# A change to a kernel

A Trainium2 kernel in Tile for eight cores. Each change is traced through the code before it is run; then its result is given, and at the end why.

## The inputs

From the reference program:

~~~python
kernel_name = 'mk_macaron_d1_jaxref_r8_68ff08'
_drawn_inputs = setup_float32
def setup_float32(seed: int=0):
    np.random.seed(seed)
    _w = jnp.asarray
    def _L0_attn_setup():
        import jax, jax.numpy as jnp
        import numpy as np
        D_MODEL = 128
        N_HEADS = 16
        D_K = D_MODEL // N_HEADS
        THETA = 10000.0
        def _rope(x, pos):
            half = D_K // 2
            inv_freq = THETA ** (-jnp.arange(0, half, dtype=jnp.float32) * 2.0 / D_K)
            ang = pos[:, None].astype(jnp.float32) * inv_freq[None, :]
            cos, sin = (jnp.cos(ang), jnp.sin(ang))
            x1, x2 = (x[..., 0::2], x[..., 1::2])
            r1 = x1 * cos - x2 * sin
            r2 = x1 * sin + x2 * cos
            out = jnp.stack([r1, r2], axis=-1).reshape(x.shape)
            return out
        key = jax.random.key(0)
        ks = jax.random.split(key, 5)
        b, s = (4, 256)
        sc = 1.0 / np.sqrt(D_MODEL)
        return {'x': jax.random.normal(ks[0], (b, s, D_MODEL), dtype=jnp.float32), 'Wq': jax.random.normal(ks[1], (D_MODEL, D_MODEL), dtype=jnp.float32) * sc, 'Wk': jax.random.normal(ks[2], (D_MODEL, D_MODEL), dtype=jnp.float32) * sc, 'Wv': jax.random.normal(ks[3], (D_MODEL, D_MODEL), dtype=jnp.float32) * sc, 'Wo': jax.random.normal(ks[4], (D_MODEL, D_MODEL), dtype=jnp.float32) * sc}
    _L0_attn_in = _L0_attn_setup()
    def _L0_ffn_setup():
        import jax, jax.numpy as jnp
        import numpy as np
        B, S, D, F, E = (4, 256, 128, 512, 8)
        LN_EPS = 1e-05
        key = jax.random.key(0)
        ks = jax.random.split(key, 6)
        sc = 0.02
        return {'x': jax.random.normal(ks[0], (B, S, D), dtype=jnp.float32), 'Wr': jax.random.normal(ks[1], (D, E), dtype=jnp.float32) * sc, 'br': jnp.zeros((E,), jnp.float32), 'ln_g': jnp.ones((D,), jnp.float32), 'ln_b': jnp.zeros((D,), jnp.float32), 'W1': jax.random.normal(ks[2], (E, D, F), dtype=jnp.float32) * sc, 'b1': jnp.zeros((E, F), jnp.float32), 'W2': jax.random.normal(ks[3], (E, F, D), dtype=jnp.float32) * sc, 'b2': jnp.zeros((E, D), jnp.float32)}
    _L0_ffn_in = _L0_ffn_setup()
    _d = {'L0_attn_x': _L0_attn_in['x'], 'L0_attn_Wq': _L0_attn_in['Wq'], 'L0_attn_Wk': _L0_attn_in['Wk'], 'L0_attn_Wv': _L0_attn_in['Wv'], 'L0_attn_Wo': _L0_attn_in['Wo'], 'L0_ffn_Wr': _L0_ffn_in['Wr'], 'L0_ffn_br': _L0_ffn_in['br'], 'L0_ffn_ln_g': _L0_ffn_in['ln_g'], 'L0_ffn_ln_b': _L0_ffn_in['ln_b'], 'L0_ffn_W1': _L0_ffn_in['W1'], 'L0_ffn_b1': _L0_ffn_in['b1'], 'L0_ffn_W2': _L0_ffn_in['W2'], 'L0_ffn_b2': _L0_ffn_in['b2']}
    _x0 = _d['L0_attn_x']
    _d['L0_attn_x'] = jax.random.normal(jax.random.fold_in(jax.random.key(0), 1), (4, 1024, 128), dtype=_x0.dtype)
    del _x0
    return _d
def setup_float32(seed=0):
    import zlib
    import numpy as np
    out = dict(_drawn_inputs(seed))
    spreads = {'L0_ffn_br': (0.0, 0.381),
     'L0_ffn_ln_g': (1.0, 0.6),
     'L0_ffn_ln_b': (0.0, 0.8),
     'L0_ffn_b1': (0.0, 0.8),
     'L0_ffn_b2': (0.0, 0.452)}
    factors = {'L0_ffn_Wr': 2.753, 'L0_ffn_W1': 4.869, 'L0_ffn_W2': 3.81}
    for name, (base, spread) in spreads.items():
        noise = np.random.default_rng([zlib.crc32(name.encode()), seed]).standard_normal(out[name].shape)
        drawn = base * np.exp(spread * noise) if base else spread * noise
        out[name] = jnp.asarray(drawn.astype(out[name].dtype))
    for name, factor in factors.items():
        out[name] = (out[name] * factor).astype(out[name].dtype)
    return out
def setup_inputs():
    return {k: jnp.asarray(v).astype(jnp.bfloat16) for k, v in setup_float32(0).items()}
~~~

## The kernel

This version passes the check below.

~~~python
import numpy as np
import ml_dtypes
import concourse.bass as bass
import concourse.tile as tile
from concourse import mybir
from concourse.replica_groups import get_cc_xor_peer_info
BF = mybir.dt.bfloat16
F32 = mybir.dt.float32
U32 = mybir.dt.uint32
A = mybir.AluOpType
F = mybir.ActivationFunctionType
POOL = mybir.EngineType.Pool
EPS = 1e-5
E = 8
SCALE = 1.0 / float(np.sqrt(8.0))
def input_shard_spec():
    return {"L0_attn_x": (("core_a", "core_b"), None, None)}
def _tables():
    ident = np.eye(128, dtype=np.float32)
    iota = np.tile(np.arange(8, dtype=np.float32)[None, :], (128, 1))
    cf = np.concatenate([ident, iota], axis=1)
    p = np.arange(128)
    m8 = (((p // 8) % 8)[:, None] == np.arange(8)[None, :]).astype(np.float32)
    m8 = np.repeat(m8[:, :, None], 64, axis=2).reshape(128, 512)
    cb = np.concatenate([ident, m8], axis=1).astype(ml_dtypes.bfloat16)
    sel = np.zeros((16, 8, 128), np.float32)
    for e in range(8):
        sel[e, e, :] = 1.0
    sel = sel.reshape(16, 1024).astype(ml_dtypes.bfloat16)
    inv = 10000.0 ** (-np.arange(4, dtype=np.float64) * 2.0 / 8.0)
    core = np.zeros((2, 128, 1088), np.float32)
    freq = inv[(p % 8) // 2]
    kk = np.arange(64)
    for c in range(2):
        pos = (np.arange(8)[:, None] * 128 + c * 64 + np.arange(64)[None, :]).reshape(-1)
        ang = freq[:, None] * pos[None, :]
        core[c, :, 0:512] = np.cos(ang)
        core[c, :, 512:1024] = np.sin(ang)
        core[c, 0:64, 1024:1088] = (kk[:, None] <= kk[None, :])
        core[c, 64:128, 1024:1088] = float(c)
    return cf, cb, sel, core.astype(ml_dtypes.bfloat16)
def _peer(arm, r_to):
    me = arm.logical
    tgt = me - me % 8 + r_to
    return get_cc_xor_peer_info(me, me ^ tgt, node_id_4=arm.node_id_4)
def kernel(tc, ins, outs):
    nc = tc.nc
    out = outs[0]
    x_in = ins["L0_attn_x"]
    cf_np, cb_np, sel_np, core_np = _tables()
    cf_d = nc.inline_tensor(cf_np, name="cf_tab")
    cb_d = nc.inline_tensor(cb_np, name="cb_tab")
    sel_d = nc.inline_tensor(sel_np, name="sel_tab")
    core_d = nc.inline_tensor(core_np, name="core_tab")
    with (
        tc.tile_pool(name="const", bufs=1) as cp,
        tc.tile_pool(name="work", bufs=2) as wp,
        tc.tile_pool(name="pp", bufs=12) as ppool,
        tc.tile_pool(name="psS", bufs=2, space=bass.MemoryType.PSUM) as psS,
        tc.tile_pool(name="psO", bufs=1, space=bass.MemoryType.PSUM) as psO,
        tc.tile_pool(name="psH", bufs=1, space=bass.MemoryType.PSUM) as psH,
        tc.tile_pool(name="psY", bufs=1, space=bass.MemoryType.PSUM) as psY,
        tc.tile_pool(name="psT", bufs=1, space=bass.MemoryType.PSUM) as psT,
    ):
        pid = nc.sync.partition_id()
        cpar = nc.sync.snap(pid % 2)
        xb = [cp.tile([128, 128], BF, name=f"xb{t}") for t in range(4)]
        xv = x_in[0, :, :].rearrange("(t h c j) d -> c h j t d", t=4, h=2, c=2)
        xall = cp.tile([128, 4, 128], BF, name="xall")
        for h in range(2):
            nc.sync.dma_start(out=xall[64 * h : 64 * h + 64, :, :], in_=xv[bass.ds(cpar, 1), h].rearrange("o j t d -> (o j) t d"))
        cf = cp.tile([128, 136], F32, name="cf")
        nc.scalar.dma_start(out=cf[:], in_=cf_d[:, :])
        wr_b = cp.tile([128, 8], BF, name="wr_b")
        nc.scalar.dma_start(out=wr_b[:], in_=ins["L0_ffn_Wr"][:, :])
        gb_b = cp.tile([128, 2], BF, name="gb_b")
        nc.gpsimd.dma_start(out=gb_b[:, 0:1], in_=ins["L0_ffn_ln_g"][:].rearrange("(p o) -> p o", o=1))
        nc.gpsimd.dma_start(out=gb_b[:, 1:2], in_=ins["L0_ffn_ln_b"][:].rearrange("(p o) -> p o", o=1))
        br_b = cp.tile([128, 8], BF, name="br_b")
        nc.gpsimd.dma_start(out=br_b[:], in_=ins["L0_ffn_br"][:].partition_broadcast(128))
        sel = cp.tile([16, 1024], BF, name="sel")
        nc.scalar.dma_start(out=sel[:], in_=sel_d[:, :])
        b1r = cp.tile([16, 512], BF, name="b1r")
        b2r = cp.tile([16, 128], BF, name="b2r")
        nc.vector.memset(b1r[:], 0.0)
        nc.vector.memset(b2r[:], 0.0)
        nc.gpsimd.dma_start(out=b1r[0:8, :], in_=ins["L0_ffn_b1"][:, :])
        nc.gpsimd.dma_start(out=b2r[8:16, :], in_=ins["L0_ffn_b2"][:, :])
        w1 = []
        w2 = []
        for q in range(4):
            a = cp.tile([128, 2, 512], BF, name=f"w1_{q}")
            nc.sync.dma_start(out=a[:], in_=ins["L0_ffn_W1"][2 * q : 2 * q + 2, :, :].rearrange("e d f -> d e f"))
            w1.append(a)
        w2t = [cp.tile([128, 4, 4, 128], BF, name=f"w2_{q}") for q in range(2)]
        cb = cp.tile([128, 640], BF, name="cb")
        nc.scalar.dma_start(out=cb[:], in_=cb_d[:, :])
        for q in range(4):
            nc.scalar.dma_start(
                out=w2t[q // 2][:, 2 * (q % 2) : 2 * (q % 2) + 2],
                in_=ins["L0_ffn_W2"][2 * q : 2 * q + 2, :, :].rearrange("e (p c) d -> p e c d", c=4),
            )
        wqkvo = cp.tile([128, 4, 128], BF, name="wqkvo")
        for i, nm in enumerate(("Wq", "Wk", "Wv", "Wo")):
            nc.sync.dma_start(out=wqkvo[:, i, :], in_=ins["L0_attn_" + nm][:, :])
        ct = cp.tile([128, 1088], BF, name="ct")
        nc.sync.dma_start(out=ct[:], in_=core_d[bass.ds(cpar, 1), :, :].rearrange("o p f -> (o p) f"))
        identf = cf[:, 0:128]
        iota8 = cf[:, 128:136]
        identb = cb[:, 0:128]
        m8 = cb[:, 128:640].rearrange("p (j q) -> p j q", j=8)
        cmask = ct[:, 1024:1088]
        wr = cp.tile([128, 8], F32, name="wr")
        nc.vector.tensor_copy(out=wr[:], in_=wr_b[:])
        gb = cp.tile([128, 2], F32, name="gb")
        nc.vector.tensor_copy(out=gb[:], in_=gb_b[:])
        br = cp.tile([128, 8], F32, name="br")
        nc.vector.tensor_copy(out=br[:], in_=br_b[:])
        nhalf = cp.tile([128, 2], F32, name="nhalf")
        nc.vector.memset(nhalf[:], -0.5)
        ln2 = cp.tile([128, 1], F32, name="ln2")
        nc.vector.memset(ln2[:], float(np.log(2.0)))
        QK = [cp.tile([128, 3, 128], BF, name=f"QK{t}") for t in range(4)]
        V = [cp.tile([128, 2, 16, 9], BF, name=f"V{t}") for t in range(4)]
        G = [cp.tile([128, 8, 128], BF, name=f"G{t}") for t in range(4)]
        x1 = [cp.tile([128, 128], F32, name=f"x1_{t}") for t in range(4)]
        x2 = [cp.tile([128, 128], F32, name=f"x2_{t}") for t in range(4)]
        for t in range(4):
            nc.gpsimd.memset(G[t][:, 1:8, :], 0.0)
            nc.gpsimd.memset(V[t][0:64, :, :, 8:9], 1.0)
        wT = cp.tile([128, 5, 128], BF, name="wT")
        woT = cp.tile([64, 2, 128], BF, name="woT")
        pw = psS.tile([128, 4, 128], BF, name="pw", tag="S")
        for i in range(3):
            nc.tensor.transpose(pw[:, i, :], wqkvo[:, i, :], identb)
        for i, dst in ((0, 0), (1, 1), (2, 4)):
            nc.scalar.copy(wT[:, dst, :], pw[:, i, :])
        for i in range(2):
            sv = pw[:, i, :].rearrange("p (i two) -> p i two", two=2)
            dv = wT[:, 2 + i, :].rearrange("p (i two) -> p i two", two=2)
            nc.scalar.mul(dv[:, :, 0], sv[:, :, 1], -1.0)
            nc.scalar.copy(dv[:, :, 1], sv[:, :, 0])
        pw2 = psS.tile([64, 2, 128], BF, name="pw2", tag="S")
        wop = cp.tile([128, 2, 64], BF, name="wop")
        wov = wqkvo[:, 3, :].rearrange("p (j two d) -> p two j d", two=2, d=8)
        for par in range(2):
            nc.scalar.copy(wop[:, par, :].rearrange("p (j d) -> p j d", d=8), wov[:, par])
            nc.tensor.transpose(pw2[:, par, :], wop[:, par, :], identb)
        nc.scalar.copy(woT[:], pw2[:])
        def layer_stats(xa):
            st = wp.tile([128, 6], F32, name="st")
            nc.vector.bn_stats(out=st[:], in_=xa)
            mv = wp.tile([128, 2], F32, name="mv")
            nc.vector.bn_aggr(out=mv[:], in_=st[:])
            return mv
        def moe(xa, dst_last, acc, pool_y, tag_y, relu_eng):
            mv = layer_stats(xa)
            ab = wp.tile([128, 2], F32, name="ab")
            nc.vector.tensor_scalar(out=ab[:, 0:1], in0=mv[:, 1:2], scalar1=1.0 + EPS, scalar2=EPS * EPS, op0=A.mult, op1=A.add)
            nc.vector.tensor_scalar(out=ab[:, 1:2], in0=mv[:, 1:2], scalar1=EPS, scalar2=None, op0=A.add)
            rr = wp.tile([128, 2], F32, name="rr")
            nc.gpsimd.tensor_tensor(out=rr[:], in0=ab[:], in1=nhalf[:], op=A.pow)
            z = wp.tile([128, 128], F32, name="z")
            nc.vector.tensor_scalar(out=z[:], in0=xa, scalar1=mv[:, 0:1], scalar2=rr[:, 0:1], op0=A.subtract, op1=A.mult)
            s = wp.tile([128, 1], F32, name="s")
            nc.vector.scalar_tensor_tensor(out=s[:], in0=rr[:, 1:2], scalar=ab[:, 0:1], in1=rr[:, 0:1], op0=A.mult, op1=A.mult)
            zps = psT.tile([128, 128], F32, name="zps", tag="t")
            nc.tensor.transpose(zps[:], z[:], identf)
            zT = wp.tile([128, 128], F32, name="zT")
            if relu_eng == "act":
                nc.scalar.copy(zT[:], zps[:])
            else:
                nc.vector.tensor_copy(out=zT[:], in_=zps[:])
            xnT = wp.tile([128, 128], BF, name="xnT")
            nc.vector.tensor_scalar(out=xnT[:], in0=zps[:], scalar1=gb[:, 0:1], scalar2=gb[:, 1:2], op0=A.mult, op1=A.add)
            lps = psT.tile([128, 8], F32, name="lps", tag="t")
            nc.tensor.matmul(lps[:], lhsT=zT[:], rhs=wr[:], start=True, stop=True)
            L = wp.tile([128, 8], F32, name="L")
            nc.vector.scalar_tensor_tensor(out=L[:], in0=lps[:], scalar=s[:], in1=br[:], op0=A.mult, op1=A.add)
            mx = wp.tile([128, 8], F32, name="mx")
            nc.vector.max(out=mx[:], in_=L[:])
            ix = wp.tile([128, 8], U32, name="ix")
            nc.vector.max_index(out=ix[:], in_max=mx[:], in_values=L[:])
            ex = wp.tile([128, 8], F32, name="ex")
            nc.vector.tensor_scalar(out=ex[:], in0=L[:], scalar1=mx[:, 0:1], scalar2=None, op0=A.subtract)
            ssum = wp.tile([128, 1], F32, name="ssum")
            ex2 = wp.tile([128, 8], F32, name="ex2")
            nc.scalar.activation(ex2[:], ex[:], F.Exp, bias=ln2[:], accum_out=ssum[:])
            rs = wp.tile([128, 1], F32, name="rs")
            nc.vector.reciprocal(out=rs[:], in_=ssum[:])
            oh = wp.tile([128, 16], F32, name="oh")
            ixf = wp.tile([128, 1], F32, name="ixf")
            nc.vector.tensor_copy(out=ixf[:], in_=ix[:, 0:1])
            nc.vector.tensor_scalar(out=oh[:, 0:8], in0=iota8, scalar1=ixf[:], scalar2=None, op0=A.is_equal)
            nc.vector.tensor_scalar(out=oh[:, 8:16], in0=oh[:, 0:8], scalar1=rs[:], scalar2=None, op0=A.mult)
            ops_ = psT.tile([16, 128], F32, name="ops", tag="t")
            nc.tensor.transpose(ops_[:], oh[:], identf)
            ohT = wp.tile([16, 128], BF, name="ohT")
            nc.vector.tensor_copy(out=ohT[:], in_=ops_[:])
            xm = wp.tile([128, 8, 128], BF, name="xm")
            for hf in range(2):
                mp = pool_y.tile([128, 4, 128], F32, name="mp", tag=tag_y)
                for e in range(4):
                    ee = hf * 4 + e
                    nc.tensor.matmul(mp[:, e, :], lhsT=sel[:, ee * 128 : ee * 128 + 128], rhs=ohT[:], start=True, stop=True)
                nc.vector.tensor_tensor(
                    out=xm[:, hf * 4 : hf * 4 + 4, :], in0=mp[:], in1=xnT[:].unsqueeze(1).to_broadcast([128, 4, 128]), op=A.mult
                )
            hp = psH.tile([128, 4, 128], F32, name="hp", tag="h")
            for c in range(4):
                nc.tensor.matmul(hp[:, c, :], lhsT=b1r[:, c::4], rhs=ohT[:], start=True, stop=False)
                for e in range(8):
                    nc.tensor.matmul(hp[:, c, :], lhsT=w1[e // 2][:, e % 2, c::4], rhs=xm[:, e, :], start=False, stop=(e == 7))
            hs = wp.tile([128, 4, 128], BF, name="hs")
            if relu_eng == "act":
                nc.scalar.activation(hs[:], hp[:], F.Relu)
            else:
                nc.vector.tensor_scalar(out=hs[:], in0=hp[:], scalar1=0.0, scalar2=None, op0=A.max)
            yb = psT.tile([128, 128], F32, name="yb", tag="t")
            nc.tensor.matmul(yb[:], lhsT=ohT[:], rhs=b2r[:], start=True, stop=True)
            nc.vector.tensor_tensor(out=acc[:], in0=yb[:], in1=xa, op=A.add)
            for hf in range(2):
                yp = pool_y.tile([128, 4, 128], F32, name="yp", tag=tag_y)
                for c in range(4):
                    nc.tensor.matmul(yp[:], lhsT=hs[:, c, :], rhs=w2t[hf][:, :, c, :], start=(c == 0), stop=(c == 3))
                for e in range(4):
                    ee = hf * 4 + e
                    o = dst_last if ee == 7 else acc[:]
                    nc.vector.scalar_tensor_tensor(out=o, in0=yp[:, e, :], scalar=oh[:, 8 + ee : 9 + ee], in1=acc[:], op0=A.mult, op1=A.add)
        def qkv(t):
            mv = layer_stats(x1[t][:])
            ab = wp.tile([128, 1], F32, name="ab2")
            nc.vector.tensor_scalar(out=ab[:], in0=mv[:, 1:2], scalar1=EPS, scalar2=None, op0=A.add)
            rr = wp.tile([128, 1], F32, name="rr2")
            nc.gpsimd.tensor_tensor(out=rr[:], in0=ab[:], in1=nhalf[:, 0:1], op=A.pow)
            xa = wp.tile([128, 128], BF, name="xa")
            nc.vector.tensor_scalar(out=xa[:], in0=x1[t][:], scalar1=mv[:, 0:1], scalar2=rr[:, 0:1], op0=A.subtract, op1=A.mult)
            xps = psT.tile([128, 128], BF, name="xps", tag="t")
            nc.tensor.transpose(xps[:], xa[:], identb)
            xaT = wp.tile([128, 128], BF, name="xaT")
            nc.vector.tensor_copy(out=xaT[:], in_=xps[:])
            qk = psH.tile([128, 4, 128], F32, name="qk", tag="h")
            for i in range(4):
                nc.tensor.matmul(qk[:, i, :], lhsT=wT[:, i, :], rhs=xaT[:], start=True, stop=True)
            t1 = wp.tile([128, 2, 128], F32, name="t1")
            t2 = wp.tile([128, 2, 128], F32, name="t2")
            cos = ct[:, t * 128 : t * 128 + 128].unsqueeze(1).to_broadcast([128, 2, 128])
            sin = ct[:, 512 + t * 128 : 640 + t * 128].unsqueeze(1).to_broadcast([128, 2, 128])
            nc.vector.tensor_tensor(out=t1[:], in0=qk[:, 0:2, :], in1=cos, op=A.mult)
            nc.vector.tensor_tensor(out=t2[:], in0=qk[:, 2:4, :], in1=sin, op=A.mult)
            nc.vector.tensor_tensor(out=QK[t][:, 0:2, :], in0=t1[:], in1=t2[:], op=A.add)
            vp = psT.tile([64, 2, 128], F32, name="vp", tag="t")
            for hb in range(2):
                nc.tensor.matmul(vp[:, hb, :], lhsT=xaT[:, 64 * hb : 64 * hb + 64], rhs=wT[:, 4, :], start=True, stop=True)
            nc.vector.tensor_copy(out=V[t][0:64, :, :, 0:8], in_=vp[:].rearrange("p s (h d) -> p s h d", d=8))
        def attention(s):
            t, hb = s // 2, s % 2
            bq = wp.tile([128, 8, 64], BF, name="bq")
            nc.vector.tensor_tensor(
                out=bq[:], in0=QK[t][:, 0, 64 * hb : 64 * hb + 64].unsqueeze(1).to_broadcast([128, 8, 64]), in1=m8, op=A.mult
            )
            P = {}
            for kt in [s] + list(range(s)):
                sp = psS.tile([128, 2, 512], F32, name="sp", tag="S")
                tk, hk = kt // 2, kt % 2
                for g in range(2):
                    for o in range(2):
                        nc.tensor.matmul(
                            sp[64 * o : 64 * o + 64, g, :],
                            lhsT=QK[tk][64 * g : 64 * g + 64, 1 + o, 64 * hk : 64 * hk + 64],
                            rhs=bq[64 * g : 64 * g + 64, :, :],
                            start=True,
                            stop=True,
                        )
                pt = ppool.tile([128, 16, 64], BF, name="pt")
                nc.scalar.activation(pt[:], sp[:].rearrange("p g f -> p (g f)"), F.Exp, scale=SCALE)
                if kt == s:
                    pm = ppool.tile([128, 16, 64], BF, name="pm", tag="pt")
                    nc.gpsimd.tensor_tensor(out=pm[:], in0=pt[:], in1=cmask.unsqueeze(1).to_broadcast([128, 16, 64]), op=A.mult)
                    pt = pm
                P[kt] = pt
            op = psO.tile([128, 8, 18], F32, name="op", tag="o")
            order = list(range(s)) + [s]
            for n, kt in enumerate(order):
                tk, hk = kt // 2, kt % 2
                for j in range(8):
                    nc.tensor.matmul(
                        op[:, j, :],
                        lhsT=P[kt][:, 2 * j : 2 * j + 2, :],
                        rhs=V[tk][:, hk, 2 * j : 2 * j + 2, :],
                        start=(n == 0 and j == 0),
                        stop=(n == len(order) - 1),
                        skip_group_check=True,
                    )
            at = wp.tile([128, 8, 8], BF, name="at")
            rz = wp.tile([128, 8], F32, name="rz")
            for par in range(2):
                ps_ = slice(64 * par, 64 * par + 64)
                nc.vector.reciprocal(out=rz[ps_, :], in_=op[ps_, :, 9 * par + 8])
                nc.vector.tensor_tensor(
                    out=at[ps_, :, :], in0=op[ps_, :, 9 * par : 9 * par + 8], in1=rz[ps_, :].unsqueeze(2).to_broadcast([64, 8, 8]), op=A.mult
                )
            aps = psT.tile([64, 128], BF, name="aps", tag="t")
            nc.tensor.transpose(aps[:], at[:].rearrange("p j d -> p (j d)"), identb)
            aT = wp.tile([64, 128], BF, name="aT")
            nc.vector.tensor_copy(out=aT[:], in_=aps[:])
            wps = psT.tile([128, 128], F32, name="wps", tag="t")
            hs_ = slice(64 * hb, 64 * hb + 64)
            for par in range(2):
                nc.tensor.matmul(wps[hs_, :], lhsT=aT[:, 64 * par : 64 * par + 64], rhs=woT[:, par, :], start=(par == 0), stop=(par == 1))
            nc.vector.tensor_tensor(out=x2[t][hs_, :], in0=wps[hs_, :], in1=x1[t][hs_, :], op=A.add)
        shared = [QK[t][:, 2, :] for t in range(4)] + [V[t][64:128] for t in range(4)] + [G[t][:, 1:8, :] for t in range(4)]
        with tc.collective(replica_groups=[list(range(8))], shared_outs=shared, sems=8) as cc:
            for t in range(4):
                moe(xall[:, t, :], x1[t][:], x1[t], psS, "S", "act")
                qkv(t)
                for arm in tc.SwitchCoreId([POOL], n=128):
                    pi = _peer(arm, (arm.logical % 8) ^ 1)
                    kw = dict(remote_sem=cc.sems[t], pid=pi.peer_pid, routing_id=pi.peer_routing_id, dma_engine_mask=pi.peer_dma_mask)
                    cc.remote_dma(QK[t][:, 2, :], QK[t][:, 1, :], **kw)
                    cc.remote_dma(V[t][64:128], V[t][0:64], **kw)
                cc.wait_inc(cc.sems[t], 32, acquire=[QK[t][:, 2, :], V[t][64:128]])
            for t in range(4):
                attention(2 * t)
                attention(2 * t + 1)
                moe(x2[t][:], G[t][:, 0, :], x2[t], psY, "y", "dve")
                for arm in tc.SwitchCoreId([POOL], n=128):
                    me = arm.logical % 8
                    if me == 0:
                        tot = 0
                        for r in range(1, 8):
                            a = get_cc_xor_peer_info(arm.logical + r, r, node_id_4=arm.node_id_4)
                            tot += bin(a.peer_dma_mask).count("1")
                        cc.wait_inc(cc.sems[4 + t], tot, acquire=[G[t][:, 1:8, :]])
                    else:
                        pi = _peer(arm, 0)
                        cc.remote_dma(
                            G[t][:, me, :], G[t][:, 0, :], remote_sem=cc.sems[4 + t],
                            pid=pi.peer_pid, routing_id=pi.peer_routing_id, dma_engine_mask=pi.peer_dma_mask,
                        )
                ov = out[:, :, :].rearrange("b (t h c j) d -> t h c j b d", t=4, h=2, c=2)
                for h in range(2):
                    for c in range(2):
                        nc.sync.dma_start(out=ov[t, h, c], in_=G[t][64 * h : 64 * h + 64, c::2, :])
~~~

## The check

Each version is built for the chip and then run in the instruction-level simulator with its race detector on. The run must end, and the outputs must be finite and agree with the reference within bounds. A version can fail by a data race, a semaphore race, a deadlock, NaN or inf, wrong values, a read of memory that it has not written, or a refusal by the build. The simulator fills memory that was never written with NaN and refuses most reads of bytes that still belong to an earlier tile. Tile gives a tile its slot at its first write; tiles of one tag take their slots in the order in which the code first writes them, while other ready work may be reordered; a deadlock over slots is found when the kernel is built.

## Change 1, to the kernel above

~~~diff
--- before.py
+++ after.py
@@ -12,13 +12,14 @@
 POOL = mybir.EngineType.Pool
 EPS = 1e-5
 E = 8
+NEG = -30000.0
 SCALE = 1.0 / float(np.sqrt(8.0))
 def input_shard_spec():
     return {"L0_attn_x": (("core_a", "core_b"), None, None)}
 def _tables():
     ident = np.eye(128, dtype=np.float32)
     iota = np.tile(np.arange(8, dtype=np.float32)[None, :], (128, 1))
-    cf = np.concatenate([ident, iota], axis=1)
+    cf = np.concatenate([ident, 8.0 - iota], axis=1)
     p = np.arange(128)
     m8 = (((p // 8) % 8)[:, None] == np.arange(8)[None, :]).astype(np.float32)
     m8 = np.repeat(m8[:, :, None], 64, axis=2).reshape(128, 512)
@@ -36,8 +37,8 @@
         ang = freq[:, None] * pos[None, :]
         core[c, :, 0:512] = np.cos(ang)
         core[c, :, 512:1024] = np.sin(ang)
-        core[c, 0:64, 1024:1088] = (kk[:, None] <= kk[None, :])
-        core[c, 64:128, 1024:1088] = float(c)
+        core[c, 0:64, 1024:1088] = np.where(kk[:, None] <= kk[None, :], 0.0, NEG)
+        core[c, 64:128, 1024:1088] = 0.0 if c else NEG
     return cf, cb, sel, core.astype(ml_dtypes.bfloat16)
 def _peer(arm, r_to):
     me = arm.logical
@@ -64,7 +65,6 @@
     ):
         pid = nc.sync.partition_id()
         cpar = nc.sync.snap(pid % 2)
-        xb = [cp.tile([128, 128], BF, name=f"xb{t}") for t in range(4)]
         xv = x_in[0, :, :].rearrange("(t h c j) d -> c h j t d", t=4, h=2, c=2)
         xall = cp.tile([128, 4, 128], BF, name="xall")
         for h in range(2):
@@ -106,7 +106,7 @@
         ct = cp.tile([128, 1088], BF, name="ct")
         nc.sync.dma_start(out=ct[:], in_=core_d[bass.ds(cpar, 1), :, :].rearrange("o p f -> (o p) f"))
         identf = cf[:, 0:128]
-        iota8 = cf[:, 128:136]
+        desc8 = cf[:, 128:136]
         identb = cb[:, 0:128]
         m8 = cb[:, 128:640].rearrange("p (j q) -> p j q", j=8)
         cmask = ct[:, 1024:1088]
@@ -116,7 +116,7 @@
         nc.vector.tensor_copy(out=gb[:], in_=gb_b[:])
         br = cp.tile([128, 8], F32, name="br")
         nc.vector.tensor_copy(out=br[:], in_=br_b[:])
-        nhalf = cp.tile([128, 2], F32, name="nhalf")
+        nhalf = cp.tile([128, 8], F32, name="nhalf")
         nc.vector.memset(nhalf[:], -0.5)
         ln2 = cp.tile([128, 1], F32, name="ln2")
         nc.vector.memset(ln2[:], float(np.log(2.0)))
@@ -147,88 +147,138 @@
             nc.scalar.copy(wop[:, par, :].rearrange("p (j d) -> p j d", d=8), wov[:, par])
             nc.tensor.transpose(pw2[:, par, :], wop[:, par, :], identb)
         nc.scalar.copy(woT[:], pw2[:])
-        def layer_stats(xa):
+        def banks(pool, tag, per, n, name):
+            got = []
+            while len(got) < n:
+                tl = pool.tile([128, per, 512], F32, name=name, tag=tag)
+                got += [tl[:, i, :] for i in range(per)]
+            return got[:n]
+        def moe(xs, nt, finish, bank, gp, evac):
+            N = nt * 128
+            ne = 4 // nt
+            mv = wp.tile([128, nt, 2], F32, name="mv", tag=f"mv{nt}")
+            for i in range(nt):
+                st = wp.tile([128, 6], F32, name="st")
+                nc.vector.bn_stats(out=st[:], in_=xs(i))
+                nc.vector.bn_aggr(out=mv[:, i, :], in_=st[:])
+            ab = wp.tile([128, 2, nt], F32, name="ab", tag=f"ab{nt}")
+            gp.tensor_scalar(out=ab[:, 0, :], in0=mv[:, :, 1], scalar1=1.0 + EPS, scalar2=EPS * EPS, op0=A.mult, op1=A.add)
+            gp.tensor_scalar(out=ab[:, 1, :], in0=mv[:, :, 1], scalar1=1.0, scalar2=EPS, op0=A.mult, op1=A.add)
+            rr = wp.tile([128, 2, nt], F32, name="rr", tag=f"rr{nt}")
+            nc.gpsimd.tensor_tensor(out=rr[:], in0=ab[:], in1=nhalf[:, 0 : 2 * nt].rearrange("p (a b) -> p a b", a=2), op=A.pow)
+            z = wp.tile([128, nt, 128], F32, name="z", tag=f"z{nt}")
+            zps = bank("t", 1)[0]
+            for i in range(nt):
+                nc.vector.tensor_scalar(
+                    out=z[:, i, :], in0=xs(i), scalar1=mv[:, i, 0:1], scalar2=rr[:, 0, i : i + 1], op0=A.subtract, op1=A.mult
+                )
+                nc.tensor.transpose(zps[:, i * 128 : i * 128 + 128], z[:, i, :], identf)
+            sA = wp.tile([128, nt], F32, name="sA", tag=f"sA{nt}")
+            gp.tensor_tensor(out=sA[:], in0=rr[:, 1, :], in1=ab[:, 0, :], op=A.mult)
+            sB = wp.tile([128, nt], F32, name="sB", tag=f"sB{nt}")
+            gp.tensor_tensor(out=sB[:], in0=sA[:], in1=rr[:, 0, :], op=A.mult)
+            zT = wp.tile([128, N], F32, name="zT", tag=f"zT{nt}")
+            evac(zT[:], zps[:, 0:N])
+            xnT = wp.tile([128, N], BF, name="xnT", tag=f"xnT{nt}")
+            nc.vector.tensor_scalar(out=xnT[:], in0=zps[:, 0:N], scalar1=gb[:, 0:1], scalar2=gb[:, 1:2], op0=A.mult, op1=A.add)
+            lps = bank("t", 1)[0][:, 0 : 8 * nt].rearrange("p (i e) -> p i e", e=8)
+            for i in range(nt):
+                nc.tensor.matmul(lps[:, i, :], lhsT=zT[:, i * 128 : i * 128 + 128], rhs=wr[:], start=True, stop=True)
+            small = lambda nm: wp.tile([128, nt, 8], F32, name=nm, tag=f"{nm}{nt}")
+            bc = lambda ap: ap.unsqueeze(2).to_broadcast([128, nt, 8])
+            L = small("L")
+            nc.vector.tensor_tensor(out=L[:], in0=lps, in1=bc(sB[:]), op=A.mult)
+            L2 = small("L2")
+            gp.tensor_tensor(out=L2[:], in0=L[:], in1=br[:].unsqueeze(1).to_broadcast([128, nt, 8]), op=A.add)
+            mx = wp.tile([128, nt], F32, name="mx", tag=f"mx{nt}")
+            nc.vector.reduce_max(out=mx[:], in_=L2[:], axis=mybir.AxisListType.X)
+            eq = small("eq")
+            gp.tensor_tensor(out=eq[:], in0=L2[:], in1=bc(mx[:]), op=A.is_equal)
+            val = small("val")
+            gp.tensor_tensor(out=val[:], in0=eq[:], in1=desc8.unsqueeze(1).to_broadcast([128, nt, 8]), op=A.mult)
+            m2 = wp.tile([128, nt], F32, name="m2", tag=f"m2{nt}")
+            nc.vector.reduce_max(out=m2[:], in_=val[:], axis=mybir.AxisListType.X)
+            ex = small("ex")
+            gp.tensor_tensor(out=ex[:], in0=L2[:], in1=bc(mx[:]), op=A.subtract)
+            ex2 = small("ex2")
+            nc.scalar.activation(ex2[:], ex[:], F.Exp, bias=ln2[:])
+            ssum = wp.tile([128, nt], F32, name="ssum", tag=f"ssum{nt}")
+            nc.vector.reduce_sum(out=ssum[:], in_=ex2[:], axis=mybir.AxisListType.X)
+            rs = wp.tile([128, nt], F32, name="rs", tag=f"rs{nt}")
+            nc.vector.reciprocal(out=rs[:], in_=ssum[:])
+            oh = wp.tile([128, nt, 16], F32, name="oh", tag=f"oh{nt}")
+            gp.tensor_tensor(out=oh[:, :, 0:8], in0=val[:], in1=bc(m2[:]), op=A.is_equal)
+            gp.tensor_tensor(out=oh[:, :, 8:16], in0=oh[:, :, 0:8], in1=bc(rs[:]), op=A.mult)
+            ops_ = bank("t", 1)[0]
+            for i in range(nt):
+                nc.tensor.transpose(ops_[0:16, i * 128 : i * 128 + 128], oh[:, i, :], identf)
+            ohT = wp.tile([16, N], BF, name="ohT", tag=f"ohT{nt}")
+            nc.vector.tensor_copy(out=ohT[:], in_=ops_[0:16, 0:N])
+            xm = wp.tile([128, 8, N], BF, name="xm", tag=f"xm{nt}", bufs=1 if nt > 1 else 2)
+            if nt == 4:
+                mk = wp.tile([128, 8, N], BF, name="mk", bufs=1)
+                for e2 in range(4):
+                    tl = psS.tile([128, 2, 512], F32, name="mp", tag="S")
+                    for k in range(2):
+                        e = 2 * e2 + k
+                        nc.tensor.matmul(tl[:, k, :], lhsT=sel[:, e * 128 : e * 128 + 128], rhs=ohT[:], start=True, stop=True)
+                    nc.scalar.copy(mk[:, 2 * e2 : 2 * e2 + 2, :], tl[:])
+                    nc.vector.tensor_tensor(
+                        out=xm[:, 2 * e2 : 2 * e2 + 2, :], in0=mk[:, 2 * e2 : 2 * e2 + 2, :],
+                        in1=xnT[:].unsqueeze(1).to_broadcast([128, 2, N]), op=A.mult,
+                    )
+            else:
+                for e0 in range(0, 8, ne):
+                    mp = bank("y", 1)[0].rearrange("p (e n) -> p e n", e=ne)
+                    for k in range(ne):
+                        e = e0 + k
+                        nc.tensor.matmul(mp[:, k, :], lhsT=sel[:, e * 128 : e * 128 + 128], rhs=ohT[:], start=True, stop=True)
+                    nc.vector.tensor_tensor(
+                        out=xm[:, e0 : e0 + ne, :], in0=mp, in1=xnT[:].unsqueeze(1).to_broadcast([128, ne, N]), op=A.mult
+                    )
+            hs = wp.tile([128, 4, N], BF, name="hs", tag=f"hs{nt}", bufs=1 if nt > 1 else 2)
+            if nt == 4:
+                for c2 in range(2):
+                    tl = psS.tile([128, 2, 512], F32, name="hp2", tag="S")
+                    for k in range(2):
+                        c = 2 * c2 + k
+                        nc.tensor.matmul(tl[:, k, :], lhsT=b1r[:, c::4], rhs=ohT[:], start=True, stop=False)
+                        for e in range(8):
+                            nc.tensor.matmul(tl[:, k, :], lhsT=w1[e // 2][:, e % 2, c::4], rhs=xm[:, e, :], start=False, stop=(e == 7))
+                        if k == 0:
+                            nc.scalar.activation(hs[:, c, :], tl[:, k, :], F.Relu)
+                        else:
+                            nc.vector.tensor_scalar(out=hs[:, c, :], in0=tl[:, k, :], scalar1=0.0, scalar2=None, op0=A.max)
+            else:
+                for c0 in range(0, 4, ne):
+                    hp = bank("h", 1)[0].rearrange("p (c n) -> p c n", c=ne)
+                    for k in range(ne):
+                        c = c0 + k
+                        nc.tensor.matmul(hp[:, k, :], lhsT=b1r[:, c::4], rhs=ohT[:], start=True, stop=False)
+                        for e in range(8):
+                            nc.tensor.matmul(hp[:, k, :], lhsT=w1[e // 2][:, e % 2, c::4], rhs=xm[:, e, :], start=False, stop=(e == 7))
+                    nc.vector.tensor_scalar(out=hs[:, c0 : c0 + ne, :], in0=hp, scalar1=0.0, scalar2=None, op0=A.max)
+            for i in range(nt):
+                sl = slice(i * 128, i * 128 + 128)
+                ysel = wp.tile([128, 8, 128], BF, name="ysel")
+                for hf in range(2):
+                    yp = bank("y", 1)[0]
+                    for c in range(4):
+                        nc.tensor.matmul(yp, lhsT=hs[:, c, sl], rhs=w2t[hf][:, :, c, :], start=(c == 0), stop=(c == 3))
+                    nc.vector.tensor_tensor(
+                        out=ysel[:, 4 * hf : 4 * hf + 4, :], in0=yp.rearrange("p (e d) -> p e d", e=4),
+                        in1=oh[:, i, 8 + 4 * hf : 12 + 4 * hf].unsqueeze(2).to_broadcast([128, 4, 128]), op=A.mult,
+                    )
+                yb = bank("t", 1)[0][:, 0:128]
+                nc.tensor.matmul(yb, lhsT=ohT[:, sl], rhs=b2r[:], start=True, stop=False)
+                for e in range(8):
+                    nc.tensor.matmul(yb, lhsT=identb, rhs=ysel[:, e, :], start=False, stop=(e == 7))
+                finish(i, yb)
+        def qkv(t):
             st = wp.tile([128, 6], F32, name="st")
-            nc.vector.bn_stats(out=st[:], in_=xa)
-            mv = wp.tile([128, 2], F32, name="mv")
+            nc.vector.bn_stats(out=st[:], in_=x1[t][:])
+            mv = wp.tile([128, 2], F32, name="mvq")
             nc.vector.bn_aggr(out=mv[:], in_=st[:])
-            return mv
-        def moe(xa, dst_last, acc, pool_y, tag_y, relu_eng):
-            mv = layer_stats(xa)
-            ab = wp.tile([128, 2], F32, name="ab")
-            nc.vector.tensor_scalar(out=ab[:, 0:1], in0=mv[:, 1:2], scalar1=1.0 + EPS, scalar2=EPS * EPS, op0=A.mult, op1=A.add)
-            nc.vector.tensor_scalar(out=ab[:, 1:2], in0=mv[:, 1:2], scalar1=EPS, scalar2=None, op0=A.add)
-            rr = wp.tile([128, 2], F32, name="rr")
-            nc.gpsimd.tensor_tensor(out=rr[:], in0=ab[:], in1=nhalf[:], op=A.pow)
-            z = wp.tile([128, 128], F32, name="z")
-            nc.vector.tensor_scalar(out=z[:], in0=xa, scalar1=mv[:, 0:1], scalar2=rr[:, 0:1], op0=A.subtract, op1=A.mult)
-            s = wp.tile([128, 1], F32, name="s")
-            nc.vector.scalar_tensor_tensor(out=s[:], in0=rr[:, 1:2], scalar=ab[:, 0:1], in1=rr[:, 0:1], op0=A.mult, op1=A.mult)
-            zps = psT.tile([128, 128], F32, name="zps", tag="t")
-            nc.tensor.transpose(zps[:], z[:], identf)
-            zT = wp.tile([128, 128], F32, name="zT")
-            if relu_eng == "act":
-                nc.scalar.copy(zT[:], zps[:])
-            else:
-                nc.vector.tensor_copy(out=zT[:], in_=zps[:])
-            xnT = wp.tile([128, 128], BF, name="xnT")
-            nc.vector.tensor_scalar(out=xnT[:], in0=zps[:], scalar1=gb[:, 0:1], scalar2=gb[:, 1:2], op0=A.mult, op1=A.add)
-            lps = psT.tile([128, 8], F32, name="lps", tag="t")
-            nc.tensor.matmul(lps[:], lhsT=zT[:], rhs=wr[:], start=True, stop=True)
-            L = wp.tile([128, 8], F32, name="L")
-            nc.vector.scalar_tensor_tensor(out=L[:], in0=lps[:], scalar=s[:], in1=br[:], op0=A.mult, op1=A.add)
-            mx = wp.tile([128, 8], F32, name="mx")
-            nc.vector.max(out=mx[:], in_=L[:])
-            ix = wp.tile([128, 8], U32, name="ix")
-            nc.vector.max_index(out=ix[:], in_max=mx[:], in_values=L[:])
-            ex = wp.tile([128, 8], F32, name="ex")
-            nc.vector.tensor_scalar(out=ex[:], in0=L[:], scalar1=mx[:, 0:1], scalar2=None, op0=A.subtract)
-            ssum = wp.tile([128, 1], F32, name="ssum")
-            ex2 = wp.tile([128, 8], F32, name="ex2")
-            nc.scalar.activation(ex2[:], ex[:], F.Exp, bias=ln2[:], accum_out=ssum[:])
-            rs = wp.tile([128, 1], F32, name="rs")
-            nc.vector.reciprocal(out=rs[:], in_=ssum[:])
-            oh = wp.tile([128, 16], F32, name="oh")
-            ixf = wp.tile([128, 1], F32, name="ixf")
-            nc.vector.tensor_copy(out=ixf[:], in_=ix[:, 0:1])
-            nc.vector.tensor_scalar(out=oh[:, 0:8], in0=iota8, scalar1=ixf[:], scalar2=None, op0=A.is_equal)
-            nc.vector.tensor_scalar(out=oh[:, 8:16], in0=oh[:, 0:8], scalar1=rs[:], scalar2=None, op0=A.mult)
-            ops_ = psT.tile([16, 128], F32, name="ops", tag="t")
-            nc.tensor.transpose(ops_[:], oh[:], identf)
-            ohT = wp.tile([16, 128], BF, name="ohT")
-            nc.vector.tensor_copy(out=ohT[:], in_=ops_[:])
-            xm = wp.tile([128, 8, 128], BF, name="xm")
-            for hf in range(2):
-                mp = pool_y.tile([128, 4, 128], F32, name="mp", tag=tag_y)
-                for e in range(4):
-                    ee = hf * 4 + e
-                    nc.tensor.matmul(mp[:, e, :], lhsT=sel[:, ee * 128 : ee * 128 + 128], rhs=ohT[:], start=True, stop=True)
-                nc.vector.tensor_tensor(
-                    out=xm[:, hf * 4 : hf * 4 + 4, :], in0=mp[:], in1=xnT[:].unsqueeze(1).to_broadcast([128, 4, 128]), op=A.mult
-                )
-            hp = psH.tile([128, 4, 128], F32, name="hp", tag="h")
-            for c in range(4):
-                nc.tensor.matmul(hp[:, c, :], lhsT=b1r[:, c::4], rhs=ohT[:], start=True, stop=False)
-                for e in range(8):
-                    nc.tensor.matmul(hp[:, c, :], lhsT=w1[e // 2][:, e % 2, c::4], rhs=xm[:, e, :], start=False, stop=(e == 7))
-            hs = wp.tile([128, 4, 128], BF, name="hs")
-            if relu_eng == "act":
-                nc.scalar.activation(hs[:], hp[:], F.Relu)
-            else:
-                nc.vector.tensor_scalar(out=hs[:], in0=hp[:], scalar1=0.0, scalar2=None, op0=A.max)
-            yb = psT.tile([128, 128], F32, name="yb", tag="t")
-            nc.tensor.matmul(yb[:], lhsT=ohT[:], rhs=b2r[:], start=True, stop=True)
-            nc.vector.tensor_tensor(out=acc[:], in0=yb[:], in1=xa, op=A.add)
-            for hf in range(2):
-                yp = pool_y.tile([128, 4, 128], F32, name="yp", tag=tag_y)
-                for c in range(4):
-                    nc.tensor.matmul(yp[:], lhsT=hs[:, c, :], rhs=w2t[hf][:, :, c, :], start=(c == 0), stop=(c == 3))
-                for e in range(4):
-                    ee = hf * 4 + e
-                    o = dst_last if ee == 7 else acc[:]
-                    nc.vector.scalar_tensor_tensor(out=o, in0=yp[:, e, :], scalar=oh[:, 8 + ee : 9 + ee], in1=acc[:], op0=A.mult, op1=A.add)
-        def qkv(t):
-            mv = layer_stats(x1[t][:])
             ab = wp.tile([128, 1], F32, name="ab2")
             nc.vector.tensor_scalar(out=ab[:], in0=mv[:, 1:2], scalar1=EPS, scalar2=None, op0=A.add)
             rr = wp.tile([128, 1], F32, name="rr2")
@@ -238,7 +288,7 @@
             xps = psT.tile([128, 128], BF, name="xps", tag="t")
             nc.tensor.transpose(xps[:], xa[:], identb)
             xaT = wp.tile([128, 128], BF, name="xaT")
-            nc.vector.tensor_copy(out=xaT[:], in_=xps[:])
+            nc.scalar.copy(xaT[:], xps[:])
             qk = psH.tile([128, 4, 128], F32, name="qk", tag="h")
             for i in range(4):
                 nc.tensor.matmul(qk[:, i, :], lhsT=wT[:, i, :], rhs=xaT[:], start=True, stop=True)
@@ -252,44 +302,42 @@
             vp = psT.tile([64, 2, 128], F32, name="vp", tag="t")
             for hb in range(2):
                 nc.tensor.matmul(vp[:, hb, :], lhsT=xaT[:, 64 * hb : 64 * hb + 64], rhs=wT[:, 4, :], start=True, stop=True)
-            nc.vector.tensor_copy(out=V[t][0:64, :, :, 0:8], in_=vp[:].rearrange("p s (h d) -> p s h d", d=8))
+            nc.scalar.copy(V[t][0:64, :, :, 0:8], vp[:].rearrange("p s (h d) -> p s h d", d=8))
         def attention(s):
             t, hb = s // 2, s % 2
             bq = wp.tile([128, 8, 64], BF, name="bq")
-            nc.vector.tensor_tensor(
+            beng = nc.vector if s < 2 else nc.gpsimd
+            beng.tensor_tensor(
                 out=bq[:], in0=QK[t][:, 0, 64 * hb : 64 * hb + 64].unsqueeze(1).to_broadcast([128, 8, 64]), in1=m8, op=A.mult
             )
-            P = {}
-            for kt in [s] + list(range(s)):
+            ob = psO.tile([128, 512], F32, name="ob", tag="o")
+            op = ob[:, 0:144].rearrange("p (j v) -> p j v", v=18)
+            for kt in range(s + 1):
                 sp = psS.tile([128, 2, 512], F32, name="sp", tag="S")
                 tk, hk = kt // 2, kt % 2
                 for g in range(2):
+                    if kt == s:
+                        nc.tensor.matmul(
+                            sp[:, g, :], lhsT=identb, rhs=cmask.unsqueeze(1).to_broadcast([128, 8, 64]), start=True, stop=False, skip_group_check=True
+                        )
                     for o in range(2):
                         nc.tensor.matmul(
                             sp[64 * o : 64 * o + 64, g, :],
                             lhsT=QK[tk][64 * g : 64 * g + 64, 1 + o, 64 * hk : 64 * hk + 64],
                             rhs=bq[64 * g : 64 * g + 64, :, :],
-                            start=True,
+                            start=(kt != s),
                             stop=True,
+                            skip_group_check=True,
                         )
                 pt = ppool.tile([128, 16, 64], BF, name="pt")
                 nc.scalar.activation(pt[:], sp[:].rearrange("p g f -> p (g f)"), F.Exp, scale=SCALE)
-                if kt == s:
-                    pm = ppool.tile([128, 16, 64], BF, name="pm", tag="pt")
-                    nc.gpsimd.tensor_tensor(out=pm[:], in0=pt[:], in1=cmask.unsqueeze(1).to_broadcast([128, 16, 64]), op=A.mult)
-                    pt = pm
-                P[kt] = pt
-            op = psO.tile([128, 8, 18], F32, name="op", tag="o")
-            order = list(range(s)) + [s]
-            for n, kt in enumerate(order):
-                tk, hk = kt // 2, kt % 2
                 for j in range(8):
                     nc.tensor.matmul(
                         op[:, j, :],
-                        lhsT=P[kt][:, 2 * j : 2 * j + 2, :],
+                        lhsT=pt[:, 2 * j : 2 * j + 2, :],
                         rhs=V[tk][:, hk, 2 * j : 2 * j + 2, :],
-                        start=(n == 0 and j == 0),
-                        stop=(n == len(order) - 1),
+                        start=(kt == 0 and j == 0),
+                        stop=(kt == s),
                         skip_group_check=True,
                     )
             at = wp.tile([128, 8, 8], BF, name="at")
@@ -300,19 +348,45 @@
                 nc.vector.tensor_tensor(
                     out=at[ps_, :, :], in0=op[ps_, :, 9 * par : 9 * par + 8], in1=rz[ps_, :].unsqueeze(2).to_broadcast([64, 8, 8]), op=A.mult
                 )
-            aps = psT.tile([64, 128], BF, name="aps", tag="t")
-            nc.tensor.transpose(aps[:], at[:].rearrange("p j d -> p (j d)"), identb)
+            aps = ob[0:64, 144:208].bitcast(BF)
+            nc.tensor.transpose(aps, at[:].rearrange("p j d -> p (j d)"), identb)
             aT = wp.tile([64, 128], BF, name="aT")
-            nc.vector.tensor_copy(out=aT[:], in_=aps[:])
-            wps = psT.tile([128, 128], F32, name="wps", tag="t")
+            nc.vector.tensor_copy(out=aT[:], in_=aps)
+            wps = ob[:, 208:336]
             hs_ = slice(64 * hb, 64 * hb + 64)
             for par in range(2):
                 nc.tensor.matmul(wps[hs_, :], lhsT=aT[:, 64 * par : 64 * par + 64], rhs=woT[:, par, :], start=(par == 0), stop=(par == 1))
             nc.vector.tensor_tensor(out=x2[t][hs_, :], in0=wps[hs_, :], in1=x1[t][hs_, :], op=A.add)
+        pools = {"t": psT, "h": psH, "y": psY}
+        def bank(tag, n):
+            return banks(pools[tag], tag, 1, n, "bk" + tag)
+        def copy_act(o, i):
+            nc.scalar.copy(o, i)
+        def copy_dve(o, i):
+            nc.vector.tensor_copy(out=o, in_=i)
+        def gather(t):
+            for arm in tc.SwitchCoreId([POOL], n=128):
+                me = arm.logical % 8
+                if me == 0:
+                    tot = 0
+                    for r in range(1, 8):
+                        a = get_cc_xor_peer_info(arm.logical + r, r, node_id_4=arm.node_id_4)
+                        tot += bin(a.peer_dma_mask).count("1")
+                    cc.wait_inc(cc.sems[4 + t], tot, acquire=[G[t][:, 1:8, :]])
+                else:
+                    pi = _peer(arm, 0)
+                    cc.remote_dma(
+                        G[t][:, me, :], G[t][:, 0, :], remote_sem=cc.sems[4 + t],
+                        pid=pi.peer_pid, routing_id=pi.peer_routing_id, dma_engine_mask=pi.peer_dma_mask,
+                    )
+            ov = out[:, :, :].rearrange("b (t h c j) d -> t h c j b d", t=4, h=2, c=2)
+            for h in range(2):
+                for c in range(2):
+                    nc.sync.dma_start(out=ov[t, h, c], in_=G[t][64 * h : 64 * h + 64, c::2, :])
         shared = [QK[t][:, 2, :] for t in range(4)] + [V[t][64:128] for t in range(4)] + [G[t][:, 1:8, :] for t in range(4)]
         with tc.collective(replica_groups=[list(range(8))], shared_outs=shared, sems=8) as cc:
-            for t in range(4):
-                moe(xall[:, t, :], x1[t][:], x1[t], psS, "S", "act")
+            def fin1(t, ps):
+                nc.vector.tensor_tensor(out=x1[t][:], in0=ps, in1=xall[:, t, :], op=A.add)
                 qkv(t)
                 for arm in tc.SwitchCoreId([POOL], n=128):
                     pi = _peer(arm, (arm.logical % 8) ^ 1)
@@ -320,25 +394,19 @@
                     cc.remote_dma(QK[t][:, 2, :], QK[t][:, 1, :], **kw)
                     cc.remote_dma(V[t][64:128], V[t][0:64], **kw)
                 cc.wait_inc(cc.sems[t], 32, acquire=[QK[t][:, 2, :], V[t][64:128]])
-            for t in range(4):
-                attention(2 * t)
-                attention(2 * t + 1)
-                moe(x2[t][:], G[t][:, 0, :], x2[t], psY, "y", "dve")
-                for arm in tc.SwitchCoreId([POOL], n=128):
-                    me = arm.logical % 8
-                    if me == 0:
-                        tot = 0
-                        for r in range(1, 8):
-                            a = get_cc_xor_peer_info(arm.logical + r, r, node_id_4=arm.node_id_4)
-                            tot += bin(a.peer_dma_mask).count("1")
-                        cc.wait_inc(cc.sems[4 + t], tot, acquire=[G[t][:, 1:8, :]])
-                    else:
-                        pi = _peer(arm, 0)
-                        cc.remote_dma(
-                            G[t][:, me, :], G[t][:, 0, :], remote_sem=cc.sems[4 + t],
-                            pid=pi.peer_pid, routing_id=pi.peer_routing_id, dma_engine_mask=pi.peer_dma_mask,
-                        )
-                ov = out[:, :, :].rearrange("b (t h c j) d -> t h c j b d", t=4, h=2, c=2)
-                for h in range(2):
-                    for c in range(2):
-                        nc.sync.dma_start(out=ov[t, h, c], in_=G[t][64 * h : 64 * h + 64, c::2, :])
+            moe(lambda i: xall[:, i, :], 4, fin1, bank, nc.vector, copy_act)
+            def moe2(t):
+                def fin2(i, ps):
+                    nc.vector.tensor_tensor(out=G[t][:, 0, :], in0=ps, in1=x2[t][:], op=A.add)
+                moe(lambda i: x2[t][:], 1, fin2, bank, nc.gpsimd, copy_dve)
+                gather(t)
+            for s in range(4):
+                attention(s)
+            moe2(0)
+            attention(4)
+            attention(5)
+            moe2(1)
+            attention(6)
+            attention(7)
+            moe2(2)
+            moe2(3)
~~~

### Trace

1. The hunks, in order.
   - Tables: `iota` becomes `8.0 - iota`. The mask in `core` becomes additive, 0 or `NEG`.
   - `xb` is removed, and `nhalf` grows to 8 columns.
   - `banks` and the new `moe` take `nt` tiles at once, with tags suffixed by `nt`. PSUM comes from tags "t", "y", "h" and "S".
   - `qkv`: two evacuations move to ScalarE.
   - `attention`: `bq` moves to Pool for s >= 2, the mask is a matmul into `sp`, and `op`, `aps` and `wps` share the one bank of `ob`.
   - `gather` is split out, `fin1` and `fin2` are callbacks, and the outer loop is reordered.

2. PSUM space. `psS` has 2 slots of `[128, 2, 512]` F32, which is 4 banks. `psO`, `psH`, `psY` and `psT` take one each, so the total is 8 of 8. `banks(..., per=1, ...)` asks for 2 KiB, one bank. SBUF grows by `xm4` 8 KiB, `mk` 8 KiB, `hs4` 4 KiB and a few 2 KiB tiles doubled; `pp` holds 12 x 2 KiB. This is far below 208 KiB.

3. Do the single "t" slots deadlock? With nt=4, first writes run `zps`, `lps`, `ops_`, `yb`(0). `finish(0, yb)` then adds it into `x1[0]` before `qkv(0)` writes `xps` and `vp`, and `yb`(1) follows. Each tile's last reader depends on nothing later in the tag. Tag "y" holds `yp`, read by the `ysel` multiply before the next. Tag "S" in nt=4 holds four `mp` and two `hp2` tiles over two slots, each drained by ACT or DVE. No cycle appears. `ob` also has one slot: it is first written at kt=0, and its last reader is the `x2` add.

4. Statistics. `ab[:, 0, :]` is var(1+eps)+eps², and `ab[:, 1, :]` is var+eps. `rr` is their power -0.5; `nhalf[:, 0 : 2 * nt]` viewed as `[128, 2, nt]` fills all 8 columns at nt=4 and is written by the memset. `sB = rr1 * ab0 * rr0` is the old `s`. Columns and meaning agree.

5. Does the top-1 selection change? `eq` marks maxima, and `val = eq * desc8` with values 8 down to 1. `m2` is the largest, so the lowest tied index wins, and `oh = (val == m2)` has a single 1. Non-maxima have val 0 and m2 >= 1. `ex2` is 2·exp, its sum comes from `reduce_sum` in F32, and `rs` keeps the half factor. Equal results.

6. Engines at nt=1, where `gp` is Pool. Its operands include `mv`, `ab`, `rr`, `sA`, `L`, `L2`, `br`, `val`, `oh`: all SBUF. The PSUM read `in0=lps` stays on `nc.vector`, as do both multiplies on `yp` and `mp`. GpSimd has no PSUM access according to the Trainium skill's page on PSUM, and none is asked of it. `bq` on Pool reads `QK` and `m8`, also SBUF.

7. Expert input at nt=4. `tl[:, k, :]` gets 512 columns, one bank per k. `mk` holds exact 0 or 1 in bf16. For e2=0 experts 0 and 1 are written, for e2=3 experts 6 and 7, so all 8 rows of `xm` exist. `hp2`: each k is a full group of 1+8 matmuls in its own bank. ACT reads bank k=0 while PE writes k=1; those are different banks. At nt=1, `ne` is 4 and `hp` has four column groups, each closed before the next `start=True`, so clearing the bank's bits harms no open sum.

8. Output. `yp` sums c=0..3, and `ysel` is gate times `yp` rounded to bf16. `yb` begins with the bias matmul (K=16, start) and adds 8 identity matmuls (K=128), stop at e=7. Only one expert is nonzero per token, so the new error is one bf16 rounding of the MoE term; the final G is bf16 anyway. The residual is added from `xall` or `x2` in F32. Mixed K inside a group already occurs with `b1r` then `w1`.

9. Is the mask matmul sound? For kt=s and g: `identb` × mask writes 128 partitions × 512 columns with `start=True`, setting all the bits. Then o=0 writes partitions 0-63 and o=1 partitions 64-127 with `start=False`, so both add. For kt<s each o starts in its own two quadrants. The mask has keys on partitions and queries on columns, matching `sp`. NEG times 0.354 is about -10600, and exp gives 0; key 0 of the own half is always unmasked, so `rz` has a positive denominator.

10. Row tiles: can the mask matmul collide with the g=1 matmul, which occupies rows 64-127? The Trainium skill's page on PSUM warns about different row tiles of one tiling mode in one bank. Here the mask spans all 128 rows and overlaps rows 64-127, so the two cannot occupy disjoint row groups. The TensorE page adds that MATMULs start and complete in order. g=0 and g=1 write separate banks. No collision follows.

11. The shared `ob` bank. `op` is columns 0-143, `aps` 144-207 (64 words = 128 bf16), `wps` 208-335: 336 of 512. At s=0, kt=0, j=0 clears the bank, and j=1..7 find clear bits and overwrite. At s=7, kt=1..7 accumulate. Does the transpose, which clears the bank's bits, destroy an open sum? It reads `at`, whose two halves need every `op` column read by DVE, so all groups are closed. `wps` par=0 needs `aT`, so `aps` has been read. Its par=1 adds on the same rows `hs_`, and only `hs_` is read. The transpose's unit step and even length place each element correctly. The dtype in and out is bf16.

12. Reads before writes. `x2[0]` gets both halves from attention 0 and 1 before `moe2(0)`; likewise 4,5 before `moe2(2)`? Correction: t = s//2, so `moe2(1)` needs s=2,3, which ran before `moe2(0)`. `moe2(2)` needs 4,5 and `moe2(3)` needs 6,7; all are earlier. `G[t][:, 0, :]` is written in `fin2` before `gather(t)`.

13. Semaphores. `cc.sems[t]` wait 32 and `cc.sems[4 + t]` keep their one sender set and one wait each. Core 0's Pool wait in `gather(0)` precedes Pool's `bq` for s=4. Peers reach their send without anything further from core 0, since all four exchanges were issued in `fin1`.

14. Removed code: `pm` and its Pool multiply go together, and `pt` feeds the PV matmuls directly. `iota8`, `xb` and `ix` have no remaining reader.

15. Weighing: no step ends in a fault. The riskiest access is the transpose into the bank that holds `op`, closed by `in0=op[ps_, :, 9 * par : 9 * par + 8]` feeding `at` first. The accumulating mask is next, closed by `start=(kt != s)`. The remainder of risk is in builder acceptance of forms such as `.bitcast(BF)` and `bufs=1` on a tile, which the printed lines do not decide. The forecast is a pass.

Verdict before the run: it passes the check (chance of passing: 80 in 100).

### Result

The version was refused by the build.

~~~text
AssertionError: tensor_tensor on nc.gpsimd: is_equal with in0 dt.float32, in1 dt.float32 and out dt.float32 has no Pool-engine datapath: with a floating-point out the Pool engine runs only pow, or add, subtract and mult on floating-point inputs (neuron-cc: NCC_IBIR766 "the Pool engine only supports pow/add/subtract/mult for float TensorTensor", or NCC_IXCG966 / NCC_IXCG083 when in0 is a 32- or 64-bit integer); use nc.vector.tensor_tensor
~~~

## Trying a fix

The message refuses a `tensor_tensor` on `nc.gpsimd` whose op is `is_equal` and whose three dtypes are float32; a floating-point out leaves Pool only pow, add, subtract and mult. In `moe`, `gp` is `nc.vector` for nt=4, but `moe2` passes `nc.gpsimd` with nt=1. The change's line `gp.tensor_tensor(out=eq[:], ...)` then compares `L2` with `mx`, all F32, and is the first such compare traced. The line that writes `oh[:, :, 0:8]` compares `val` with `m2` on the same engine and would be refused next. As `tensor_tensor`, both compares must run on VectorE, as the message advises. Changing the argument of `moe2` would also do, but would take the permitted mult, add and subtract work off Pool, which the change placed there.

~~~diff
--- before.py
+++ after.py
@@ -194,5 +194,5 @@
             nc.vector.reduce_max(out=mx[:], in_=L2[:], axis=mybir.AxisListType.X)
             eq = small("eq")
-            gp.tensor_tensor(out=eq[:], in0=L2[:], in1=bc(mx[:]), op=A.is_equal)
+            nc.vector.tensor_tensor(out=eq[:], in0=L2[:], in1=bc(mx[:]), op=A.is_equal)
             val = small("val")
             gp.tensor_tensor(out=val[:], in0=eq[:], in1=desc8.unsqueeze(1).to_broadcast([128, nt, 8]), op=A.mult)
@@ -208,5 +208,5 @@
             nc.vector.reciprocal(out=rs[:], in_=ssum[:])
             oh = wp.tile([128, nt, 16], F32, name="oh", tag=f"oh{nt}")
-            gp.tensor_tensor(out=oh[:, :, 0:8], in0=val[:], in1=bc(m2[:]), op=A.is_equal)
+            nc.vector.tensor_tensor(out=oh[:, :, 0:8], in0=val[:], in1=bc(m2[:]), op=A.is_equal)
             gp.tensor_tensor(out=oh[:, :, 8:16], in0=oh[:, :, 0:8], in1=bc(rs[:]), op=A.mult)
             ops_ = bank("t", 1)[0]
~~~

Both compares now run on VectorE for either nt. The remaining Pool tensor_tensor ops are pow, mult, add and subtract on floating-point SBUF operands. Values, tiles and space totals stay the same, and Tile orders the added crossings between Pool and VectorE. The early refusal could hide a later one, of the Pool `tensor_scalar`, the bitcast transpose in `ob` or the mask matmul sharing a bank with half-height matmuls. A pass is still the likelier result. Chance of passing: 77 in 100.

The patched version passed the check.

The run confirms that with both `is_equal` lines on `nc.vector` the version builds and passes in the simulator; it was not run on a chip. The patch cures the fault for the check and adds no order beyond the data's own. It gives up only Pool's two compares at nt=1; the other `gp` work stays there. No run tested either hunk alone, so a refusal of the `oh` compare by itself was not seen.

## Why change 1 failed

The rule that decides comes from the build's message: with a floating-point output, Pool's `tensor_tensor` runs only pow, or add, subtract and mult on floating-point inputs. Before the change the one-hot compare stood on `nc.vector`, as a `tensor_scalar` against `ixf`, and the maximum was found there with `max` and `max_index`. Every `tensor_tensor` on Pool was then a pow or a mult, so none broke the rule.

On a chip. The build refuses this version, so no program exists and nothing reaches a chip.

The trace in hindsight. Step 6 fell short. It tested the Pool operands only for memory, "all SBUF", and never looked at `op=`, so legality of the ALU operation was assumed. Step 5 had just walked through `eq` and the `oh` compare, but only for values. Setting `op=A.is_equal` beside the last-but-one argument of `moe(lambda i: x2[t][:], 1, fin2, bank, nc.gpsimd, copy_dve)` shows the fault.

Step 15 placed the remaining builder risk in forms such as `.bitcast(BF)` and `bufs=1`; the build stopped elsewhere, and the patched version passed with both of these in place. Step 13's claim that a Pool wait runs in `gather(0)` is false: `cc.wait_inc` by default only declares a count and holds no engine.

To carry over. When an elementwise `tensor_tensor` moves to Pool, directly or through an engine parameter such as `gp`, check its `op` and dtypes as well as its memory: with a floating-point output the build accepts only pow, or add, subtract and mult on floating-point inputs, so a float `is_equal` is refused.
